# A change to a kernel

A Trainium2 kernel in raw Bass. Each change is traced through the code before it is run; then its result is given, and at the end why.

## The inputs

From the reference program:

~~~python
kernel_name = 'mk_hybrid_d2_jaxref_r8_a6b881'
~~~

The reference program's inputs, by name, type and shape:

~~~text
L0_attn_a_x: float32 [2, 1024, 128]
L0_attn_a_Wq: float32 [128, 128]
L0_attn_a_bq: float32 [128]
L0_attn_a_Wk: float32 [128, 128]
L0_attn_a_bk: float32 [128]
L0_attn_a_Wv: float32 [128, 128]
L0_attn_a_bv: float32 [128]
L0_attn_a_Wo: float32 [128, 128]
L0_attn_a_bo: float32 [128]
L0_attn_b_wqk: float32 [128, 128]
L0_attn_b_wov: float32 [128, 128]
L0_ffn_gate_w: float32 [8, 128]
L0_ffn_w1: float32 [8, 128, 128]
L0_ffn_b1: float32 [8, 128]
L0_ffn_w2: float32 [8, 128, 128]
L0_ffn_b2: float32 [8, 128]
L0_ffn_w3: float32 [8, 128, 128]
L0_ffn_b3: float32 [8, 128]
L0_ffn_sw1: float32 [256, 128]
L0_ffn_sw2: float32 [256, 128]
L0_ffn_sw3: float32 [128, 256]
L1_attn_a_Wq: float32 [128, 128]
L1_attn_a_bq: float32 [128]
L1_attn_a_Wk: float32 [128, 128]
L1_attn_a_bk: float32 [128]
L1_attn_a_Wv: float32 [128, 128]
L1_attn_a_bv: float32 [128]
L1_attn_a_Wo: float32 [128, 128]
L1_attn_a_bo: float32 [128]
L1_attn_a_pos_emb: float32 [1, 8, 125]
L1_attn_b_qA: float32 [4, 4, 4]
L1_attn_b_qS: float32 [4, 32, 32]
L1_attn_b_qb: float32 [128]
L1_attn_b_kA: float32 [4, 4, 4]
L1_attn_b_kS: float32 [4, 32, 32]
L1_attn_b_kb: float32 [128]
L1_attn_b_vA: float32 [4, 4, 4]
L1_attn_b_vS: float32 [4, 32, 32]
L1_attn_b_vb: float32 [128]
L1_attn_b_oA: float32 [4, 4, 4]
L1_attn_b_oS: float32 [4, 32, 32]
L1_attn_b_ob: float32 [128]
L1_attn_b_g1: float32 [128]
L1_attn_b_b1: float32 [128]
L1_attn_b_g2: float32 [128]
L1_attn_b_b2: float32 [128]
L1_ffn_Wqkv: float32 [6, 128, 3072]
L1_ffn_q_scale: float32 [6, 64]
L1_ffn_k_scale: float32 [6, 64]
L1_ffn_Wo: float32 [6, 1024, 128]
L1_ffn_ln_g: float32 [6, 128]
L1_ffn_ln_b: float32 [6, 128]
L1_ffn_W1: float32 [6, 128, 682]
L1_ffn_b1: float32 [6, 682]
L1_ffn_W2: float32 [6, 341, 128]
L1_ffn_b2: float32 [6, 128]
~~~

## The kernel

This version passes the check below. Parts that the changes do not touch are left out, as marked.

~~~python
from contextlib import ExitStack
import numpy as np
import concourse.bass as bass
from concourse import mybir
F32 = mybir.dt.float32
BF16 = mybir.dt.bfloat16
ALU = mybir.AluOpType
ACT = mybir.ActivationFunctionType
AX = mybir.AxisListType.X
P = 128
B, L, D = 2, 1024, 128
NT = B * L // P
TB = L // P
NG = NT // 4
EPS = 1e-5
NEG = -3.0e38
FAR = -1.0e25
A_WIN, A_H, A_DH = 64, 16, 8
E_N, I_SH = 8, 256
H, DH = 16, 8
DEPTH, LH, LD, LW = 6, 16, 64, 32
INNER = LH * LD
HID = int(D * 4 * 2 / 3)
HCH = [128, 128, HID - 256]
HALF = LD // 2
def over(ap, axis, shape):
    return ap.unsqueeze(axis).to_broadcast(shape)
class Chain:
    def __init__(self, engine, sem):
        self.engine, self.sem, self.n = engine, sem, 0
    def step(self, instruction):
        self.n += 1
        instruction.then_inc(self.sem, 1)
    def wait(self):
        self.engine.wait_ge(self.sem, self.n)
def build(nc, t, out):
    ctx = ExitStack()
    with ctx:
        te, ve, ac, gp, sp = nc.tensor, nc.vector, nc.scalar, nc.gpsimd, nc.sync
        every = []
        def signals(names):
            made = [ctx.enter_context(nc.semaphore(n)) for n in names.split()]
            every.extend(made)
# ... lines 44 to 49 stand in the diff
        PS = ctx.enter_context(nc.psum_tensor("PS", [P, 8, 512], F32))
        def flat(a, b):
            return PS[:, a:b, :].rearrange("p a b -> p (a b)")
        X = sb("X", P, NT, D)
        ident = sb("ident", P, P)
        XNT = sb("XNT", P, A_WIN + NT * P)
        XN = sb("XN", P, NT, D)
        xn4 = sb("xn4", P, 2, 4, D)
        xT4 = sb("xT4", P, 2, 4 * P)
        stats = sb("stats", P, 2, 4, 6)
# ... lines 60 to 65 stand in the diff
            nc.all_engine_barrier(sems_to_clear=range(low, high + 1))
            V.n = G.n = 0
        def row(name, n):
            return t[name].rearrange("(a n) -> a n", a=1).to_broadcast([P, n])
        def column(name):
            return t[name].rearrange("(n a) -> n a", a=1)
        def load(*pairs):
            for dst, src in pairs:
                sp.dma_start(dst, src).then_inc(loaded, 16)
# ... lines 75 to 80 stand in the diff
                m = ve.bn_stats(stats[:, par, j, :], src[:, 4 * g + j, :])
            V.step(m)
            V.wait()
# ... lines 84 to 86 left out
            V.wait()
            ve.tensor_scalar(rstd[:, par, :], meanvar[:, par, :, 1], EPS, None, ALU.add).then_inc(var_out)
        def norm_root(g):
            gp.wait_ge(var_out, g + 1)
            gp.tensor_tensor(rstd[:, g % 2, :], rstd[:, g % 2, :], minus_half[:, 0:4], ALU.pow).then_inc(rstd_out)
        def norm_apply(g, src, xn, turned=True, affine=None):
            par = g % 2
            ve.wait_ge(rstd_out, g + 1)
            if turned and g >= 2:
                ve.wait_ge(turn_mm, g - 1)
            V.wait()
# ... lines 98 to 100 left out
            if affine is not None:
                gain, shift = affine
                V.step(m)
                V.wait()
                V.step(ve.tensor_tensor(xn, xn, over(gain[:, :], 1, [P, 4, D]), ALU.mult))
                V.wait()
# ... lines 107 to 122 left out
        def begin():
            sp.dma_start(X[:, :, :], t["x"].rearrange("b (i p) d -> p (b i) d", p=P)).then_inc(loaded, 16)
            sp.dma_start(ident[:, :], t["ident"]).then_inc(loaded, 16)
            G.step(gp.memset(minus_half[:, :], -0.5))
            G.step(gp.memset(XNT[:, 0:A_WIN], 0.0))
            G.wait()
# ... lines 129 to 132 left out
        def window_attention():
            with ExitStack() as own:
                def sl(name, *shape):
                    return own.enter_context(nc.sbuf_tensor("a_" + name, list(shape), F32))
                W_K, VR = A_WIN + P, 4
                wq, wk, wv, wo = (sl(n, P, D) for n in ("wq", "wk", "wv", "wo"))
                bq, bk = sl("bq", P, 1), sl("bk", P, 1)
                bv, bo = sl("bv", P, D), sl("bo", P, D)
                headmask = sl("headmask", P, 4)
                qT = sl("qT", P, 2, P)
                kT = sl("kT", P, W_K)
                kTm = sl("kTm", P, 2, 4, W_K)
                vc = sl("vc", P, VR, 2, A_H, A_DH + 1)
                S = sl("S", P, 2, A_H, P)
# ... lines 147 to 150 left out
                G.wait()
                for dst, src in ((wq[:, :], t["a_wqT"]), (wk[:, :], t["a_wkT"]), (wv[:, :], t["a_wvT"]), (wo[:, :], t["a_woT"]),
                                 (headmask[:, :], t["a_headmask"]), (bq[:, :], column("a_bq")), (bk[:, :], column("a_bk")),
                                 (bv[:, :], row("a_bv", D)), (bo[:, :], row("a_bo", D))):
# ... lines 155 to 160 stand in the diff
                    def project_v(i):
                        if i >= 1:
# ... lines 163 to 175 left out
                    def scores(i, k):
# ... lines 177 to 181 left out
                        for c in range(2):
                            for g in (2 * k, 2 * k + 1):
                                rows = slice(32 * g, 32 * g + 32)
# ... lines 185 to 298 left out
                def dve():
# ... lines 300 to 307 left out
                    def softmax(i, k):
# ... lines 309 to 318 left out
                        ve.tensor_tensor(S[:, i % 2, 8 * k:8 * k + 8, :], banks, over(m8, 2, [P, 8, P]), ALU.subtract).then_inc(sub_out)
                    def divide(i):
# ... lines 321 to 323 left out
                        V.wait()
# ... lines 325 to 350 left out
                def pool():
                    for g in range(NG):
                        norm_root(g)
                    for i in range(NT):
# ... lines 355 to 360 left out
                        if i == 1:
                            gp.wait_ge(xn_out, NG)
                            gp.tensor_tensor(X[:, :, :], X[:, :, :], over(bo[:, :], 1, [P, NT, D]), ALU.add).then_inc(bias_out)
# ... lines 364 to 370 left out
        gate_out, scores_out, mask_out, hin_out, sg_out, y_out, y3_out, zadd_out = signals(
            "f_gate_out f_scores_out f_mask_out f_hin_out f_sg_out f_y_out f_y3_out f_zadd_out")
        x3m_out, tree_out = signals("f_x3m_out f_tree_out")
        def mixture(tag):
# ... lines 375 to 387 stand in the diff
                gt, eq = sl("gt", P, NT, E_N * E_N), sl("eq", P, NT, E_N * E_N)
# ... lines 389 to 404 stand in the diff
                    def turn(i):
                        for n, bank in ((0, 6), (1, 5)):
# ... lines 407 to 414 left out
                    def up(i):
# ... lines 416 to 424 left out
                        te.matmul(PS[:, 4, :], xt(i), sw12[:, :], start=True, stop=True).then_inc(up_mm)
# ... lines 426 to 493 left out
                def dve():
# ... lines 495 to 534 left out
                    def down(i):
# ... lines 536 to 538 left out
                        for n, bank in ((0, 7), (1, 5)):
                            ve.wait_ge(y_mm, 2 * i + n + 1)
                            ve.tensor_tensor(y[:, 4 * n:4 * n + 4, :], PS[:, bank, :].rearrange("p (e d) -> p e d", e=4),
                                             b2[:, 4 * n:4 * n + 4, :], ALU.add).then_inc(y_out)
# ... lines 543 to 550 left out
                    for g in range(NG):
                        ve.wait_ge(gate_mm, g + 1)
                        ve.tensor_copy(sc[:, 4 * g:4 * g + 4, :], PS[:, 1 + g, 0:4 * E_N].rearrange("p (j e) -> p j e", j=4)).then_inc(gate_out)
                    ve.wait_ge(gate_out, NG)
                    scores()
                    for i in range(NT + 1):
                        if i:
                            ve.wait_ge(z_mm, i)
                            ve.tensor_tensor(X[:, i - 1, :], PS[:, 4, I_SH:I_SH + D], X[:, i - 1, :], ALU.add).then_inc(zadd_out)
# ... lines 560 to 566 left out
                def pool():
                    for g in range(NG):
                        norm_root(g)
                    for i in range(NT + 1):
                        if i < NT:
# ... lines 572 to 574 left out
                            G.wait()
                            gp.tensor_tensor(x, x, over(mask[:, i, :], 2, [P, E_N, D]), ALU.mult).then_inc(x3m_out)
                        if i:
                            y = y8[:, (i - 1) % 2, :, :]
                            gp.wait_ge(y3_out, i)
                            for n in (4, 2, 1):
                                G.step(gp.tensor_tensor(y[:, 0:n, :], y[:, 0:n, :], y[:, n:2 * n, :], ALU.add))
                                G.wait()
# ... lines 583 to 589 left out
        q_mm, xv_mm, s_mm, s_turn, out_mm = signals("b_q_mm b_xv_mm b_s_mm b_s_turn b_out_mm")
        exp1_out, pT1_out, QT_out, XV_out, nmx_out, rs_out, oadd_out = signals(
            "b_exp_out b_pT_out b_QT_out b_XV_out b_nmx_out b_rs_out b_add_out")
        def causal_attention():
# ... lines 594 to 607 stand in the diff
                    return [(0, min(4, blocks(i)))] + ([(4, blocks(i))] if blocks(i) > 4 else [])
                def turns(i):
                    return sum(len(halves(j)) for j in range(i))
                def pe():
                    def scores(i):
# ... lines 613 to 615 left out
                        for n, (lo, hi) in enumerate(halves(i)):
                            at = A_WIN + (i // TB) * L + lo * P
# ... lines 618 to 637 left out
                    for g in range(NG):
# ... lines 639 to 642 left out
                        te.matmul(PS[:, 1 + g % 2, :], wqk[:, :], kept_T(g), start=True, stop=True).then_inc(q_mm)
                        for j in range(4):
                            at = A_WIN + (4 * g + j) * P
# ... lines 646 to 686 left out
                def dve():
                    def maximum(i):
# ... lines 689 to 693 left out
                        V.wait()
                        V.step(ve.tensor_reduce(mx[:, k:k + 1], seen[:, 0:width], AX, ALU.max))
                        V.wait()
# ... lines 697 to 736 left out
            return ap.rearrange("p (i h) -> p i h", h=H)
        def cope_attention():
# ... lines 739 to 748 stand in the diff
                tab = sl("tab", P, 2, 3, P)
                gates = sl("gates", P, 2, 2, P)
                w1, w2 = sl("w1", P, 2, 2, P), sl("w2", P, 2, 2, P)
# ... lines 752 to 762 stand in the diff
                    for g in range(NG):
                        norm_turn(g, xn4[:, g % 2, :, :])
# ... lines 765 to 770 left out
                def act():
# ... lines 772 to 777 left out
                    ac.activation(gates[:, :, :, :], dots[:, :, :, :], ACT.Tanh, scale=float(DH) ** -0.5 / 2).then_inc(tanh_out)
                    ac.wait_ge(logit_out, 1)
                    ac.activation(dots[:, :, :, :], dots[:, :, :, :], ACT.Exp).then_inc(prob_out)
                def dve():
                    scale, two = float(DH) ** -0.5, [P, 2, 2, P]
                    def then(m):
                        V.step(m)
                        V.wait()
                    norm_stats(0, X)
                    for g in range(NG):
# ... lines 788 to 791 left out
                        ve.tensor_tensor(group(qkv, g), PS[:, 1:5, 0:3 * D], over(bqkv[:, :], 1, [P, 4, 3 * D]), ALU.add).then_inc(qkv_out)
# ... lines 793 to 859 left out
                def pool_out():
                    for g in range(NG):
                        gp.tensor_tensor(group(X, g), group(X, g), over(bo[:, :], 1, [P, 4, D]), ALU.add).then_inc(bias_in)
# ... lines 863 to 872 left out
        kv_mm, kv_out, lq_mm, lq_out, lo_mm, lo_out = signals("d_kv_mm d_kv_out d_q_mm d_q_out d_o_mm d_o_out")
        def linear_attention():
            f, S4 = 4, D // 4
            with ExitStack() as own:
# ... lines 877 to 886 stand in the diff
                prod, prod2 = sl("prod", P, TB, D), sl("prod2", P, TB, D)
# ... lines 888 to 902 stand in the diff
                def turn_copies(mm):
# ... lines 904 to 911 left out
                def biased(to, bank_cols, bias, out_sem):
                    ve.tensor_tensor(to, bank_cols, over(bias, 1, [P, 4, D]), ALU.add).then_inc(out_sem)
# ... lines 914 to 924 left out
                def dve_keys_values():
                    for m4, n in enumerate("qkvo"):
                        shape = [P, f, S4]
                        for k in range(f):
                            to = (ws[n] if k == 0 else tmp)[:, :].rearrange("p (j l) -> p j l", j=f)
# ... lines 930 to 968 left out
                def dve_attend():
                    at = np.float32(np.pi / 2) * np.arange(1, B + 1, dtype=np.float32) / np.float32(B)
# ... lines 971 to 973 left out
                    for s in range(2):
                        for k in range(2):
                            then(ve.tensor_tensor(prod[:, :, :], q[:, TB * s:TB * (s + 1), :], kv[:, TB * k:TB * (k + 1), 0:D], ALU.mult))
                            to = heads(dots[:, s, k, :])
# ... lines 978 to 1027 left out
        rq_out, rk_out, ssr_out, ss_out, rn_out, ms_out, rsum_out, y_add = signals(
            "l_rq_out l_rk_out l_ssr_out l_ss_out l_rn_out l_sub_out l_rsum_out l_y_add")
        aq_out, ak_out, qr_out, kr_out, halo_out, pn_out, rot_out = signals("l_aq_out l_ak_out l_qr_out l_kr_out l_halo_out l_pn_out l_rot_out")
# ... lines 1031 to 1037 stand in the diff
                def sl(name, *shape, dtype=F32):
# ... lines 1039 to 1054 stand in the diff
                QR, KR = sl("QR", P, 2, LH, LD), sl("KR", P, 2, LH, LD)
                UQ, UK = sl("UQ", P, LH, LD), sl("UK", P, LH, LD)
                qT = sl("qT", P, 8, P)
                kT = sl("kT", P, 8, LW + 2 * P)
                Vt = sl("Vt", P, 2, INNER)
# ... lines 1060 to 1065 left out
                xsh, xnorm = sl("xsh", P, 2, 4, D), xn4[:, 0, :, :]
                xnT = xn4[:, 1, :, :].rearrange("p j d -> p (j d)")
                fst, fmv, frs, fmid, fneg = sl("fst", P, 4, 6), sl("fmv", P, 4, 2), sl("frs", P, 4), sl("fmid", P, 4), sl("fneg", P, 4)
# ... lines 1069 to 1082 stand in the diff
                    return g if r == 0 and 0 <= g < FG else None
                def past(s, k):
                    return max(0, min(FG, (s - k) // 4 + 1))
                def at_ge(engine, sem, value):
                    if value > 0:
                        engine.wait_ge(sem, value)
                def layer(n):
                    return n // NT
                def slot(n):
                    return LW + P * (n % 2)
                def pe():
# ... lines 1094 to 1097 left out
                    def scores(n):
# ... lines 1099 to 1106 left out
                        first = 1 if n % TB else 0
# ... lines 1108 to 1110 left out
                        lo = slot(n) - LW
# ... lines 1112 to 1119 left out
                    def tile_T(n):
                        return XST[:, (n % NT) * P:(n % NT + 1) * P]
                    def weights(n, a, b):
                        return wqkv[:, layer(n) % 2, a:b]
# ... lines 1124 to 1130 stand in the diff
                        for b in range(2):
                            te.matmul(PS[:, b, :], tile_T(n), weights(n, b * 512, (b + 1) * 512), start=True, stop=True).then_inc(q_pr)
                    def project_k(n):
# ... lines 1134 to 1136 left out
                        for b in range(2):
                            te.matmul(PS[:, 2 + b, :], tile_T(n), weights(n, INNER + b * 512, INNER + (b + 1) * 512), start=True, stop=True).then_inc(k_pr)
# ... lines 1139 to 1150 left out
                    def values(n):
                        te.wait_ge(v_spread, 160 * (n + 1))
# ... lines 1153 to 1188 left out
                        to_bank(4, [xnorm[:, j, :] for j in range(4)]).then_inc(n_turn)
                    def up(s, g, c):
# ... lines 1191 to 1197 stand in the diff
                        elif c == 1:
                            te.wait_ge(y_add, min(s, NL))
                        te.matmul(PS[0:n, bank, :], w1[:, l % 2, HID + c * P:HID + c * P + n], xnT[:, :], start=True, stop=True)
                        te.matmul(PS[0:n, bank + 1, :], w1[:, l % 2, c * P:c * P + n], xnT[:, :], start=True, stop=True).then_inc(f_up)
                    def down(s, g):
                        te.wait_ge(h_out, 3 * g + 3)
                        te.wait_ge(ms_out, 2 * min(s + 1, NL))
                        for j in range(4):
                            for c, n in enumerate((P, P, HCH[2] + 1)):
                                m = te.matmul(PS[:, 4, j * D:(j + 1) * D], hT[0:n, c, j * P:(j + 1) * P], w2[0:n, g // NG % 2, c, :],
                                              start=(c == 0), stop=(c == 2))
# ... lines 1209 to 1214 stand in the diff
                        turn_x(g)
                    for s in range(-2, 4 * FG + 8):
# ... lines 1217 to 1247 left out
                def act():
# ... lines 1249 to 1269 left out
                    def values_out(n):
                        ac.wait_ge(val_mm, n + 1)
                        at_ge(ac, ot_turn, 2 * n)
                        for r in range(2):
                            ac.copy(O[:, :, r, :], PS[:, 6 + r, :].rearrange("p (c d) -> p c d", d=LD)).then_inc(ov_out)
# ... lines 1275 to 1279 left out
                    def copy_v(n):
                        ac.wait_ge(v_pr, n + 1)
                        at_ge(ac, v_spread, 160 * n)
                        ac.copy(Vt[:, n % 2, :], flat(0, 2)).then_inc(V_out)
                    def turned(n, c):
                        for b in range(2):
# ... lines 1286 to 1289 left out
                            lo = slot(n)
                            dst = kT[:, 4 * b:4 * b + 4, lo:lo + P] if c else qT[:, 4 * b:4 * b + 4, :]
                            ac.copy(dst, PS[:, 2 * c + b, :].rearrange("p (c q) -> p c q", c=4)).then_inc(r_copy)
                    def copy_x(count, g):
# ... lines 1294 to 1298 left out
                        ac.copy(XST[64:, g * 512 + 1:g * 512 + 1 + n], PS[64:, 4, 0:n]).then_inc(XST_out)
                    def normalise(g):
                        ac.wait_ge(fmid_out, g + 1)
                        at_ge(ac, n_turn, g)
                        for j in range(4):
                            m = ac.activation(xnorm[:, j, :], xsh[:, g % 2, j, :], ACT.Identity, scale=frs[:, j:j + 1], bias=fmid[:, j:j + 1])
                        m.then_inc(xnorm_out)
# ... lines 1306 to 1312 stand in the diff
                        n, at = HCH[c], 3 * g + c
                        ac.wait_ge(f_up, at + 1)
                        at_ge(ac, h_out, at - 1)
                        ac.activation(gl[0:n, at % 2, :], PS[0:n, UP[c], :], ACT.Gelu, bias=b1[0:n, g // NG % 2, 1, c:c + 1]).then_inc(gelu_out)
# ... lines 1317 to 1357 left out
                def dve():
                    def softmax(n):
# ... lines 1360 to 1366 left out
                        ve.tensor_tensor(Pm[:, n % 2, :, 0, :], banks[0], over(mx[:, 0, :], 2, [P, 8, 2 * LW]), ALU.subtract).then_inc(ms_out)
                        V.wait()
                        ve.tensor_tensor(Pm[:, n % 2, :, 1, :], banks[1], over(mx[:, 1, :], 2, [P, 8, 2 * LW]), ALU.subtract).then_inc(ms_out)
                    def rotate(n, c):
# ... lines 1371 to 1377 left out
                        for b in range(2):
                            ve.wait_ge(sq_out, 4 * n + 2 * c + b + 1)
                            src = PS[:, 2 * c + b, :].rearrange("p (h d) -> p h d", d=LD)
                            heads = slice(8 * b, 8 * b + 8)
                            ve.tensor_tensor(R[:, n % 2, heads, :], src, over(rot[:, par, 2 * c, i, :], 1, [P, 8, LD]), ALU.mult)
                            for k in range(2):
                                lo, hi = k * HALF, (1 - k) * HALF
# ... lines 1385 to 1387 left out
                    def sums(n):
                        ve.wait_ge(e_out, 2 * n + 2)
                        V.wait()
                        V.step(ve.tensor_reduce(sm[:, :], Pm[:, n % 2, :, :, :].rearrange("p c r k -> p (c r) k"), AX, ALU.add))
                        V.wait()
                        at_ge(ve, pn_out, n)
                        ve.reciprocal(rs[:, :], sm[:, :]).then_inc(rsum_out)
                    def square_sums(n):
                        for c in range(2):
                            ve.wait_ge(sq_out, 4 * n + 2 * c + 2)
                            ve.tensor_reduce(sums2[:, c * LH:(c + 1) * LH, 0], sq[:, c, :].rearrange("p (h d) -> p h d", d=LD), AX, ALU.add).then_inc(ssr_out)
# ... lines 1399 to 1401 left out
                        ve.tensor_reduce(ssq[:, :], sums2[:, :, :], AX, ALU.max).then_inc(ss_out)
# ... lines 1403 to 1410 left out
                    def statistics(g):
                        ve.wait_ge(shifted, 64 * (g // 2 + 1) + 48 * ((g + 1) // 2))
                        V.wait()
# ... lines 1414 to 1417 left out
                        V.wait()
# ... lines 1419 to 1421 left out
                        V.wait()
                        ve.tensor_tensor(fneg[:, :], zero[:, :], fmv[:, :, 0], ALU.subtract)
                        ve.tensor_tensor(frs[:, :], fmv[:, :, 1], eps[:, :], ALU.add).then_inc(fvar_out)
# ... lines 1425 to 1428 left out
                    def gate(g, c):
                        n, at = HCH[c], 3 * g + c
                        ve.wait_ge(gelu_out, at + 1)
# ... lines 1432 to 1434 left out
                    def down_add(g):
# ... lines 1436 to 1439 left out
                        if g >= FG - NG:
                            ve.wait_ge(f_add, g + 1)
                            V.step(ve.tensor_tensor(group(X, g % NG), group(X, g % NG), yg, ALU.add))
                    norm_stats(0, X)
                    for g in range(NG):
# ... lines 1445 to 1450 stand in the diff
                            rotate(s + 2, 0)
# ... lines 1452 to 1470 left out
                def pool():
                    def last_roots(n):
# ... lines 1473 to 1477 left out
                        G.wait()
                        G.step(gp.tensor_tensor(itm[:, :], itm[:, :], ssq[:, :], ALU.mult))
                        G.wait()
                        G.step(gp.tensor_scalar(itm[:, :], itm[:, :], -0.5, 1.5, ALU.mult, ALU.add))
                        G.wait()
                        gp.tensor_tensor(r, itm[:, :], y0[:, :], ALU.mult).then_inc(rn_out)
                    def scale_k(n):
# ... lines 1485 to 1487 left out
                        gp.tensor_tensor(kr, kr, over(rn[:, n % 2, LH:], 2, [P, LH, LD]), ALU.mult).then_inc(kr_out)
                    def scale_q(n):
# ... lines 1490 to 1492 left out
                        gp.tensor_tensor(qr, qr, over(rn[:, n % 2, 0:LH], 2, [P, LH, LD]), ALU.mult).then_inc(qr_out)
# ... lines 1494 to 1505 left out
                    def normalise_weights(n):
                        pm = Pm[:, n % 2, :, :, :].rearrange("p c r k -> p (c r) k")
                        gp.wait_ge(rsum_out, n + 1)
                        gp.tensor_tensor(pm, pm, over(rs[:, :], 2, [P, 16, 2 * LW]), ALU.mult).then_inc(pn_out)
                    def root(g):
                        gp.wait_ge(fvar_out, g + 1)
# ... lines 1512 to 1518 stand in the diff
                            for k in range(2):
                                lo, hi = k * HALF, (1 - k) * HALF
# ... lines 1521 to 1528 stand in the diff
                            last_roots(s + 1)
# ... lines 1530 to 1540 left out
                        if measured is not None:
                            root(measured)
# ... lines 1543 to 1572 stand in the diff
                        for r in range(2):
                            cols = Vt[:, n % 2, r * 512:(r + 1) * 512].rearrange("p (c d) -> p c d", d=LD)
                            before = Vt[:, (n - 1) % 2, r * 512:(r + 1) * 512].rearrange("p (c d) -> p c d", d=LD)
                            sp.dma_start(V2[64 * r:64 * r + LW, 0, :, :], before[P - LW:P]).then_inc(v_spread, 16)
                            sp.dma_start(V2[64 * r + LW:64 * r + 64, 0, :, :], cols[0:LW]).then_inc(v_spread, 16)
                            for w in range(1, 4):
                                sp.dma_start(V2[64 * r:64 * r + 64, w, :, :], cols[LW * (w - 1):LW * (w + 1)]).then_inc(v_spread, 16)
                    def shift(g):
                        par, tiles = g % 2, slice(4 * (g % NG), 4 * (g % NG) + 4)
                        sp.wait_ge(y_add, 4 * g + 4)
                        at_ge(sp, xnorm_out, g)
                        sp.dma_start(xsh[:, par, :, 0:D // 2], Y[:, tiles, 0:D // 2]).then_inc(shifted, 16)
                        sp.dma_start(xsh[1:P, par, :, D // 2:], Y[0:P - 1, tiles, D // 2:]).then_inc(shifted, 16)
                        inner = slice(tiles.start, tiles.stop - 1)
                        sp.dma_start(xsh[0:1, par, 1:, D // 2:], Y[P - 1:P, inner, D // 2:]).then_inc(shifted, 16)
# ... lines 1588 to 1597 stand in the diff
                        done = phase(s, 4)
# ... lines 1599 to 1605 stand in the diff
                                load_rotary(l)
                            if i == 2:
                                if l >= 2:
                                    sp.wait_ge(v_pr, NT * (l - 1))
                                    sp.wait_ge(out_pr, NT * (l - 1))
# ... lines 1611 to 1613 left out
                            if i == 9:
                                if l >= 2:
                                    sp.wait_ge(f_down, NG * (l - 1))
# ... lines 1617 to 1624 left out
        window_attention()
        mixture("f_")
# ... lines 1627 to 1632 stand in the diff
        sp.dma_start(out.rearrange("b (i p) d -> p (b i) d", p=P), X[:, :, :]).then_inc(loaded, 16)
        sp.wait_ge(loaded, 16)
def tables():
# ... lines 1636 to 1641 left out
    half = np.arange(0, LD, 2, dtype=f)
# ... lines 1643 to 1652 left out
    first = allowed & ((np.arange(P)[:, None] >= LW) | (k >= LW))
# ... lines 1654 to 1668 left out
        for part in "ASb":
# ... lines 1670 to 1680 left out
    for n, src in (("wqkv", "Wqkv"), ("wo", "Wo"), ("qs", "q_scale"), ("ks", "k_scale")):
        w = a[f"L1_ffn_{src}"]
        arrays[f"l_{n}"] = w
    for n, src in (("w1", "W1"), ("b1", "b1"), ("w2", "W2"), ("b2", "b2"), ("g", "ln_g"), ("b", "ln_b")):
# ... lines 1685 to 1693 left out
~~~

## The check

Each version is built for the chip and then run in the instruction-level simulator with its race detector on. The run must end, and the outputs must be finite and agree with the reference within bounds. A version can fail by a data race, a semaphore race, a deadlock, NaN or inf, wrong values, a read of memory that it has not written, or a refusal by the build. The simulator fills memory that was never written with NaN and refuses most reads of bytes that still belong to an earlier tile.

## Change 1, to the kernel above

~~~diff
--- before.py
+++ after.py
@@ -44,6 +44,7 @@
             return made
         def sb(name, *shape):
             return ctx.enter_context(nc.sbuf_tensor(name, list(shape), F32))
+        early_in, w_attn, w_rot, w_ffn = (ctx.enter_context(nc.semaphore(n)) for n in ("early_in", "l_w_attn", "l_w_rot", "l_w_ffn"))
         dve_own, pool_own, loaded = signals("dve_own pool_own loaded")
         var_out, rstd_out, xn_out, turn_mm, xT_out, xT_free = signals("var_out rstd_out xn_out turn_mm xT_out xT_free")
         V, G = Chain(ve, dve_own), Chain(gp, pool_own)
@@ -60,6 +61,29 @@
         meanvar = sb("meanvar", P, 2, 4, 2)
         rstd = sb("rstd", P, 2, 4)
         minus_half = sb("minus_half", P, 2 * H)
+        wqkv = sb("l_wqkv", P, 2, 3 * INNER)
+        wo = sb("l_wo", P, 2, LH // 2, D)
+        w1 = sb("l_w1", P, 2, 2 * HID)
+        w2 = sb("l_w2", P, 2, 3, D)
+        b1 = sb("l_b1", P, 2, 2, 3)
+        lng, lnb = sb("l_lng", P, 2, 1), sb("l_lnb", P, 2, 1)
+        qs, ks = sb("l_qs", P, 2, LD), sb("l_ks", P, 2, LD)
+        rot = sb("l_rot", P, 2, 4, TB, LD)
+        mask = ctx.enter_context(nc.sbuf_tensor("l_mask", [P, 2, 2 * LW], BF16))
+        ident_b = ctx.enter_context(nc.sbuf_tensor("ident_b", [P, P], BF16))
+        d_fact, d_blocks = sb("d_fact", P, 4, 4, 4), sb("d_blocks", P, 4, 4, D // 4)
+        d_bias, d_gain = sb("d_bias", P, 4, D), sb("d_gain", P, 4, D)
+        first = ctx.enter_context(ExitStack())
+        def se(name, *shape):
+            return first.enter_context(nc.sbuf_tensor(name, list(shape), F32))
+        f_gate = se("f_gate", P, E_N)
+        f_w13, f_w2 = se("f_w13", P, 2, E_N, D), se("f_w2", P, E_N, D)
+        f_b1, f_b2, f_b3 = (se(n, P, E_N, D) for n in ("f_b1", "f_b2", "f_b3"))
+        f_sw12, f_sw3 = se("f_sw12", P, 2 * I_SH), se("f_sw3", P, 2, D)
+        f_lower = se("f_lower", P, E_N, E_N)
+        b_wqk, b_wov, b_future = se("b_wqk", P, D), se("b_wov", P, D), se("b_future", P, P)
+        c_w, c_bqkv = se("c_w", P, 3 * D), se("c_bqkv", P, 3 * D)
+        c_wo, c_bo, c_pos = se("c_wo", P, D), se("c_bo", P, D), se("c_pos_rows", P, DH, 3)
         def fence():
             low, high = every[0].num, every[-1].num
             assert [s.num for s in every] == list(range(low, high + 1))
@@ -75,6 +99,60 @@
             sp.wait_ge(loaded, 16 * len(pairs))
         def group(src, g):
             return src[:, 4 * g:4 * g + 4, :]
+        def load_attention(l, k):
+            if k < 12:
+                part = slice(k * 256, (k + 1) * 256)
+                sp.dma_start(wqkv[:, l % 2, part], t["l_wqkv"][l % DEPTH][:, part]).then_inc(w_attn, 16)
+            else:
+                half = slice((k - 12) * 4, (k - 11) * 4)
+                sp.dma_start(wo[:, l % 2, half, :], t["l_wo"][l % DEPTH].rearrange("(c p) d -> p c d", p=P)[:, half, :]).then_inc(w_attn, 16)
+        def load_rotary(l):
+            par, m = l % 2, l % DEPTH
+            for r in range(4):
+                sp.dma_start(rot[:, par, r, :, :], t["l_rot"][r].rearrange("(i p) d -> p i d", p=P)).then_inc(w_rot, 16)
+            sp.dma_start(qs[:, par, :], t["l_qs"][m:m + 1, :].to_broadcast([P, LD])).then_inc(w_rot, 16)
+            sp.dma_start(ks[:, par, :], t["l_ks"][m:m + 1, :].to_broadcast([P, LD])).then_inc(w_rot, 16)
+        def load_ffn(l):
+            par, m = l % 2, l % DEPTH
+            sp.dma_start(w1[:, par, :], t["l_w1"][m]).then_inc(w_ffn, 16)
+            for c, n in enumerate(HCH):
+                sp.dma_start(w2[0:n, par, c, :], t["l_w2"][m, c * P:c * P + n, :]).then_inc(w_ffn, 16)
+                for k in range(2):
+                    at = k * HID + c * P
+                    sp.dma_start(b1[0:n, par, k, c:c + 1], t["l_b1"][m, at:at + n].rearrange("(p c) -> p c", c=1)).then_inc(w_ffn, 16)
+            sp.dma_start(w2[HCH[2]:HCH[2] + 1, par, 2, :], t["l_b2"][m:m + 1, :]).then_inc(w_ffn, 16)
+            sp.dma_start(lng[:, par, :], t["l_g"][m].rearrange("(p c) -> p c", c=1)).then_inc(w_ffn, 16)
+            sp.dma_start(lnb[:, par, :], t["l_b"][m].rearrange("(p c) -> p c", c=1)).then_inc(w_ffn, 16)
+        def load_early():
+            def spread(name):
+                return t[name].rearrange("e d -> (e d)").rearrange("(a n) -> a n", a=1).to_broadcast([P, E_N * D])
+            pairs = [(f_gate[:, :], t["f_gateT"]), (f_w13[:, 0, :, :], t["f_w1T"].rearrange("e d h -> d e h")),
+                     (f_w13[:, 1, :, :], t["f_w3T"].rearrange("e d h -> d e h")), (f_w2[:, :, :], t["f_w2T"].rearrange("e h d -> h e d")),
+                     (f_b1[:, :, :].rearrange("p e d -> p (e d)"), spread("f_b1")),
+                     (f_b2[:, :, :].rearrange("p e d -> p (e d)"), spread("f_b2")),
+                     (f_b3[:, :, :].rearrange("p e d -> p (e d)"), spread("f_b3")),
+                     (f_sw12[:, :], t["f_sw12T"]), (f_sw3[:, :, :], t["f_sw3T"].rearrange("(c p) d -> p c d", p=P)),
+                     (f_lower[:, :, :].rearrange("p a b -> p (a b)"), row("f_lower", E_N * E_N)),
+                     (b_wqk[:, :], t["b_wqk"]), (b_wov[:, :], t["b_wov"]), (b_future[:, :], t["b_future"])]
+            pairs += [(c_w[:, n * D:(n + 1) * D], t[("c_wq", "c_wk", "c_wv")[n]]) for n in range(3)]
+            pairs += [(c_bqkv[:, n * D:(n + 1) * D], row(("c_bq", "c_bk", "c_bv")[n], D)) for n in range(3)]
+            pairs += [(c_wo[:, :], t["c_wo"]), (c_bo[:, :], row("c_bo", D))]
+            pairs += [(c_pos[:, d, :], t["c_pos"][0, d:d + 1, 0:3].to_broadcast([P, 3])) for d in range(DH)]
+            pairs += [(mask[:, :, :], t["l_mask"]), (ident_b[:, :], t["ident_b"])]
+            for m4, n in enumerate("qkvo"):
+                for i in range(4):
+                    rows = slice(i * (D // 4), (i + 1) * (D // 4))
+                    pairs += [(d_blocks[rows, m4, :, :], t[f"d_{n}S"].rearrange("n k l -> k n l")),
+                              (d_fact[rows, m4, :, :], t[f"d_{n}A"][:, i:i + 1, :].rearrange("n i j -> i n j").to_broadcast([D // 4, 4, 4]))]
+                pairs.append((d_bias[:, m4, :], row(f"d_{n}b", D)))
+            pairs += [(d_gain[:, k, :], row(n, D)) for k, n in enumerate(("d_g1", "d_b1", "d_g2", "d_b2"))]
+            for to, src in pairs:
+                sp.dma_start(to, src).then_inc(early_in, 16)
+            load_rotary(0)
+            for k in range(14):
+                load_attention(0, k)
+            load_ffn(0)
+            sp.wait_ge(early_in, 16 * len(pairs))
         def norm_stats(g, src):
             par = g % 2
             for j in range(4):
@@ -155,6 +233,7 @@
                     sp.dma_start(dst, src).then_inc(loaded, 16)
                 sp.wait_ge(loaded, 16 * 11)
                 fence()
+                load_early()
                 def xw(i, a, b):
                     return XNT[:, i * P + a:i * P + b]
                 def pe():
@@ -375,13 +454,8 @@
             with ExitStack() as own:
                 def sl(name, *shape):
                     return own.enter_context(nc.sbuf_tensor(tag + name, list(shape), F32))
-                gate = sl("gate", P, E_N)
-                w13 = sl("w13", P, 2, E_N, D)
-                w2 = sl("w2", P, E_N, D)
-                b1, b2, b3 = (sl(n, P, E_N, D) for n in ("b1", "b2", "b3"))
-                sw12 = sl("sw12", P, 2 * I_SH)
-                sw3 = sl("sw3", P, 2, D)
-                lower = sl("lower", P, E_N, E_N)
+                gate, w13, w2, sw12, sw3, lower = f_gate, f_w13, f_w2, f_sw12, f_sw3, f_lower
+                b1, b2, b3 = f_b1, f_b2, f_b3
                 sc = sl("sc", P, NT, E_N)
                 mask = sl("mask", P, NT, E_N)
                 r1 = sl("r1", P, NT)
@@ -389,16 +463,6 @@
                 hin, x3 = sl("hin", P, 2, E_N, D), sl("x3", P, 2, E_N, D)
                 hT, y8 = sl("hT", P, E_N, D), sl("y8", P, 2, E_N, D)
                 sg, sT = sl("sg", P, I_SH), sl("sT", P, I_SH)
-                def spread(name):
-                    return t[name].rearrange("e d -> (e d)").rearrange("(a n) -> a n", a=1).to_broadcast([P, E_N * D])
-                load((gate[:, :], t["f_gateT"]), (w13[:, 0, :, :], t["f_w1T"].rearrange("e d h -> d e h")),
-                     (w13[:, 1, :, :], t["f_w3T"].rearrange("e d h -> d e h")), (w2[:, :, :], t["f_w2T"].rearrange("e h d -> h e d")),
-                     (b1[:, :, :].rearrange("p e d -> p (e d)"), spread("f_b1")),
-                     (b2[:, :, :].rearrange("p e d -> p (e d)"), spread("f_b2")),
-                     (b3[:, :, :].rearrange("p e d -> p (e d)"), spread("f_b3")),
-                     (sw12[:, :], t["f_sw12T"]), (sw3[:, :, :], t["f_sw3T"].rearrange("(c p) d -> p c d", p=P)),
-                     (lower[:, :, :].rearrange("p a b -> p (a b)"), row("f_lower", E_N * E_N)))
-                fence()
                 def xt(i):
                     return XNT[:, A_WIN + i * P:A_WIN + (i + 1) * P]
                 def pe():
@@ -594,14 +658,11 @@
             with ExitStack() as own:
                 def sl(name, *shape):
                     return own.enter_context(nc.sbuf_tensor("b_" + name, list(shape), F32))
-                wqk, wov = sl("wqk", P, D), sl("wov", P, D)
-                future = sl("future", P, P)
+                wqk, wov, future = b_wqk, b_wov, b_future
                 QT = sl("QT", P, NT * P)
                 XV = sl("XV", P, NT, D)
                 S, pT = sl("S", P, 2, L), sl("pT", P, 2, L)
                 mx, nmx, sm, rs = (sl(n, P, 4) for n in ("mx", "nmx", "sm", "rs"))
-                load((wqk[:, :], t["b_wqk"]), (wov[:, :], t["b_wov"]), (future[:, :], t["b_future"]))
-                fence()
                 def blocks(i):
                     return i % TB + 1
                 def halves(i):
@@ -739,10 +800,7 @@
             with ExitStack() as own:
                 def sl(name, *shape):
                     return own.enter_context(nc.sbuf_tensor("c_" + name, list(shape), F32))
-                w = sl("w", P, 3 * D)
-                bqkv = sl("bqkv", P, 3 * D)
-                wo, bo = sl("wo", P, D), sl("bo", P, D)
-                pos_rows = sl("pos_rows", P, DH, 3)
+                w, bqkv, wo, bo, pos_rows = c_w, c_bqkv, c_wo, c_bo, c_pos
                 qkv = sl("qkv", P, NT, 3 * D)
                 prod, prod2 = sl("prod", P, TB, D), sl("prod2", P, TB, D)
                 dots = sl("dots", P, 2, 2, P)
@@ -752,11 +810,6 @@
                 d1, d2 = sl("d1", P, 2, P), sl("d2", P, 2, P)
                 mx = sl("mx", P, 2, P)
                 att = sl("att", P, NT, D)
-                load(*[(w[:, n * D:(n + 1) * D], t[("c_wq", "c_wk", "c_wv")[n]]) for n in range(3)],
-                     *[(bqkv[:, n * D:(n + 1) * D], row(("c_bq", "c_bk", "c_bv")[n], D)) for n in range(3)],
-                     (wo[:, :], t["c_wo"]), (bo[:, :], row("c_bo", D)),
-                     *[(pos_rows[:, d, :], t["c_pos"][0, d:d + 1, 0:3].to_broadcast([P, 3])) for d in range(DH)])
-                fence()
                 def part(s, n):
                     return qkv[:, TB * s:TB * (s + 1), n * D:(n + 1) * D]
                 def pe():
@@ -877,10 +930,9 @@
                 def sl(name, *shape):
                     return own.enter_context(nc.sbuf_tensor("d_" + name, list(shape), F32))
                 ws = {n: sl("w" + n, P, D) for n in "qkvo"}
-                bs = {n: sl("b" + n, P, D) for n in "qkvo"}
-                fact = sl("fact", P, 4, f, f)
-                blocks = sl("blocks", P, 4, f, S4)
-                g1, b1, g2, b2 = (sl(n, P, D) for n in ("g1", "b1", "g2", "b2"))
+                bs = {n: d_bias[:, m4, :] for m4, n in enumerate("qkvo")}
+                fact, blocks = d_fact, d_blocks
+                g1, b1, g2, b2 = (d_gain[:, k, :] for k in range(4))
                 tmp = sl("tmp", P, D)
                 q, kv = sl("q", P, NT, D), sl("kv", P, NT, 2 * D)
                 QN = sl("QN", P, NT, D)
@@ -888,15 +940,6 @@
                 dots = sl("dots", P, 2, 2, P)
                 den = sl("den", P, 2, P)
                 att = sl("att", P, NT, D)
-                pairs = []
-                for m4, n in enumerate("qkvo"):
-                    for i in range(f):
-                        lo = i * S4
-                        pairs += [(blocks[lo:lo + S4, m4, :, :], t[f"d_{n}S"].rearrange("n k l -> k n l")),
-                                  (fact[lo:lo + S4, m4, :, :], t[f"d_{n}A"][:, i:i + 1, :].rearrange("n i j -> i n j").to_broadcast([S4, f, f]))]
-                    pairs.append((bs[n][:, :], row(f"d_{n}b", D)))
-                load(*pairs, *[(b[:, :], row(n, D)) for b, n in ((g1, "d_g1"), (b1, "d_b1"), (g2, "d_g2"), (b2, "d_b2"))])
-                fence()
                 def then(m):
                     V.step(m)
                     V.wait()
@@ -1031,7 +1074,7 @@
         n_turn, f_up, f_down, x_turn = signals("l_n_turn l_up_mm l_down_mm l_x_turn")
         nT_out, gelu_out, XST_out = signals("l_nT_out l_gelu_out l_XST_out")
         fvar_out, fmid_out, xnorm_out, h_out, f_add, froot_out = signals("l_fvar_out l_fmid_out l_xnorm_out l_h_out l_f_add l_froot_out")
-        v_spread, w_attn, w_rot, w_ffn, shifted = signals("l_v_spread l_w_attn l_w_rot l_w_ffn l_shifted")
+        v_spread, ready, shifted = signals("l_v_spread l_ready l_shifted")
         NL, FG = NT * DEPTH, NG * DEPTH
         def local_stack(tag):
             with ExitStack() as own:
@@ -1039,16 +1082,7 @@
                     return own.enter_context(nc.sbuf_tensor(tag + name, list(shape), dtype))
                 Y = XN
                 XST = XNT[:, A_WIN:]
-                wqkv = sl("wqkv", P, 2, 3 * INNER)
-                wo = sl("wo", P, 2, LH // 2, D)
-                w1 = sl("w1", P, 2, 2 * HID)
-                w2 = sl("w2", P, 2, 3, D)
-                b1 = sl("b1", P, 2, 2, 3)
-                lng, lnb = sl("lng", P, 2, 1), sl("lnb", P, 2, 1)
-                qs, ks = sl("qs", P, 2, LD), sl("ks", P, 2, LD)
-                rot = sl("rot", P, 2, 4, TB, LD)
-                mask = sl("mask", P, 2, 2 * LW, dtype=BF16)
-                ident_b = sl("ident_b", P, P, dtype=BF16)
+                base = 0 if tag == "l_" else DEPTH
                 sq = sl("sq", P, 2, INNER)
                 ssq, y0, itm = (sl(n, P, 2 * LH) for n in ("ssq", "y0", "itm"))
                 rn = sl("rn", P, 2, 2 * LH)
@@ -1069,14 +1103,6 @@
                 sums2 = sl("sums2", P, 2 * LH, 2)
                 zero, eps = sl("zero", P, 4), sl("eps", P, 4)
                 gl, hT = xT4, sl("hT", P, 3, 512)
-                load((mask[:, :, :], t["l_mask"]), (ident_b[:, :], t["ident_b"]))
-                for part in (XST[64:, :], xsh[0:1, :, :, :], kT[:, :, 0:LW], Vt[:, :, :]):
-                    G.step(gp.memset(part, 0.0))
-                    G.wait()
-                for part, value in ((hT[64:, 2, :], 1.0), (sums2[:, :, :], 1e-24), (zero[:, :], 0.0), (eps[:, :], EPS)):
-                    G.step(gp.memset(part, value))
-                    G.wait()
-                fence()
                 UP = (0, 4, 2)
                 def phase(s, k):
                     g, r = divmod(s - k, 4)
@@ -1124,7 +1150,7 @@
                     def project_q(n):
                         te.wait_ge(XST_out, NG * layer(n) + n % NT // 4 + 1)
                         if n % NT == 0:
-                            te.wait_ge(w_attn, 224 * (layer(n) + 1))
+                            te.wait_ge(w_attn, 224 * (base + layer(n) + 1))
                         at_ge(te, rq_out, n)
                         at_ge(te, r_copy, 4 * (n - 1))
                         at_ge(te, h_out, 3 * past(n - 3, 6) - 2)
@@ -1191,7 +1217,7 @@
                         l, n, bank = g // NG, HCH[c], UP[c]
                         if c == 0:
                             te.wait_ge(nT_out, g + 1)
-                            te.wait_ge(w_ffn, 208 * (l + 1))
+                            te.wait_ge(w_ffn, 208 * (base + l + 1))
                             te.wait_ge(V_out, min(s + 1, NL))
                             te.wait_ge(r_copy, 4 * min(s + 2, NL))
                             at_ge(te, h_out, 3 * g)
@@ -1209,6 +1235,7 @@
                         m.then_inc(f_down)
                     def turn_x(g):
                         to_bank(4, [Y[:, 4 * g + j, :] for j in range(4)]).then_inc(x_turn)
+                    te.wait_ge(ready, 1)
                     for g in range(NG):
                         te.wait_ge(xn_out, g + 1)
                         at_ge(te, XST_out, g)
@@ -1306,7 +1333,7 @@
                     def copy_norm(g):
                         l = g // NG
                         ac.wait_ge(n_turn, g + 1)
-                        ac.wait_ge(w_ffn, 208 * (l + 1))
+                        ac.wait_ge(w_ffn, 208 * (base + l + 1))
                         at_ge(ac, f_up, 3 * g)
                         ac.activation(xnT[:, :], PS[:, 4, :], ACT.Identity, scale=lng[:, l % 2, :], bias=lnb[:, l % 2, :]).then_inc(nT_out)
                     def gelu(g, c):
@@ -1445,6 +1472,7 @@
                         if g < NG - 1:
                             norm_stats(g + 1, X)
                         norm_apply(g, X, group(Y, g), turned=False)
+                    ve.wait_ge(ready, 2)
                     for s in range(-2, 4 * FG + 8):
                         widened, narrowed, measured = phase(s, 6), phase(s, 7), phase(s, 5)
                         if s + 2 < NL:
@@ -1512,7 +1540,7 @@
                         gp.tensor_tensor(frs[:, :], frs[:, :], minus_half[:, 0:4], ALU.pow).then_inc(froot_out)
                     def rotary(l):
                         par = l % 2
-                        gp.wait_ge(w_rot, 96 * (l + 1))
+                        gp.wait_ge(w_rot, 96 * (base + l + 1))
                         for r, scale in ((0, qs), (2, ks)):
                             table = rot[:, par, r, :, :]
                             gp.tensor_tensor(table, table, over(scale[:, par, :], 1, [P, TB, LD]), ALU.mult)
@@ -1521,8 +1549,18 @@
                                 table = rot[:, par, r + 1, :, lo:lo + HALF]
                                 m = gp.tensor_tensor(table, table, over(scale[:, par, hi:hi + HALF], 1, [P, TB, HALF]), ALU.mult)
                         m.then_inc(rot_out)
+                    for column in (0, L):
+                        G.step(gp.memset(XST[64:, column:column + 1], 0.0))
+                        G.wait()
+                    gp.memset(kT[:, :, 0:LW], 0.0).then_inc(ready)
                     for g in range(NG):
                         norm_root(g)
+                    gp.wait_ge(rstd_out, NG)
+                    for part, value in ((Vt[P - LW:, 1, :], 0.0), (xsh[0:1, :, :, :], 0.0), (hT[64:, 2, :], 1.0), (sums2[:, :, :], 1e-24),
+                                        (zero[:, :], 0.0)):
+                        G.step(gp.memset(part, value))
+                        G.wait()
+                    gp.memset(eps[:, :], EPS).then_inc(ready)
                     rotary(0)
                     for s in range(-2, 4 * FG + 8):
                         if 0 <= s + 1 < NL:
@@ -1543,30 +1581,6 @@
                         if s % NT == 8 and layer(s) + 1 < DEPTH:
                             rotary(layer(s) + 1)
                 def transfers():
-                    def load_attention(l, k):
-                        if k < 12:
-                            part = slice(k * 256, (k + 1) * 256)
-                            sp.dma_start(wqkv[:, l % 2, part], t["l_wqkv"][l][:, part]).then_inc(w_attn, 16)
-                        else:
-                            half = slice((k - 12) * 4, (k - 11) * 4)
-                            sp.dma_start(wo[:, l % 2, half, :], t["l_wo"][l].rearrange("(c p) d -> p c d", p=P)[:, half, :]).then_inc(w_attn, 16)
-                    def load_rotary(l):
-                        par = l % 2
-                        for r in range(4):
-                            sp.dma_start(rot[:, par, r, :, :], t["l_rot"][r].rearrange("(i p) d -> p i d", p=P)).then_inc(w_rot, 16)
-                        sp.dma_start(qs[:, par, :], t["l_qs"][l:l + 1, :].to_broadcast([P, LD])).then_inc(w_rot, 16)
-                        sp.dma_start(ks[:, par, :], t["l_ks"][l:l + 1, :].to_broadcast([P, LD])).then_inc(w_rot, 16)
-                    def load_ffn(l):
-                        par = l % 2
-                        sp.dma_start(w1[:, par, :], t["l_w1"][l]).then_inc(w_ffn, 16)
-                        for c, n in enumerate(HCH):
-                            sp.dma_start(w2[0:n, par, c, :], t["l_w2"][l, c * P:c * P + n, :]).then_inc(w_ffn, 16)
-                            for k in range(2):
-                                at = k * HID + c * P
-                                sp.dma_start(b1[0:n, par, k, c:c + 1], t["l_b1"][l, at:at + n].rearrange("(p c) -> p c", c=1)).then_inc(w_ffn, 16)
-                        sp.dma_start(w2[HCH[2]:HCH[2] + 1, par, 2, :], t["l_b2"][l:l + 1, :]).then_inc(w_ffn, 16)
-                        sp.dma_start(lng[:, par, :], t["l_g"][l].rearrange("(p c) -> p c", c=1)).then_inc(w_ffn, 16)
-                        sp.dma_start(lnb[:, par, :], t["l_b"][l].rearrange("(p c) -> p c", c=1)).then_inc(w_ffn, 16)
                     def spread_v(n):
                         sp.wait_ge(V_out, n + 1)
                         at_ge(sp, val_mm, n)
@@ -1588,10 +1602,7 @@
                         if par == 0:
                             last = tiles.stop - 1
                             sp.dma_start(xsh[0:1, 1, 0, D // 2:], Y[P - 1:P, last, D // 2:]).then_inc(shifted, 16)
-                    load_rotary(0)
-                    for k in range(14):
-                        load_attention(0, k)
-                    load_ffn(0)
+                    sp.wait_ge(ready, 2)
                     for s in range(-2, 4 * FG + 8):
                         if 0 <= s < NL:
                             spread_v(s)
@@ -1599,7 +1610,7 @@
                         if done is not None:
                             shift(done)
                         l, i = layer(s) + 1, s % NT
-                        if 0 <= s and l < DEPTH:
+                        if 0 <= s and (l < DEPTH or l == DEPTH and base == 0):
                             if i == 1:
                                 if l >= 2:
                                     sp.wait_ge(rk_out, NT * (l - 1))
@@ -1627,6 +1638,7 @@
         causal_attention()
         mixture("g_")
         cope_attention()
+        first.close()
         local_stack("l_")
         linear_attention()
         local_stack("m_")
~~~

### Trace

1. Hunks in order.
- H1: new semaphores `early_in, w_attn, w_rot, w_ffn`, created outside `signals`, before `dve_own`.
- H2: persistent SBUF tiles (`wqkv` to `rot`, BF16 `mask` and `ident_b`, `d_*`), and a `first` stack with the `f_*`, `b_*`, `c_*` weights.
- H3: `load_attention`, `load_rotary`, `load_ffn` move to build level with `l % DEPTH`; `load_early` is new.
- H4: the window phase calls `load_early()` after its fence.
- H5-H12: mixture, causal, cope and linear lose their tiles, loads and opening fences.
- H13-H15: `ready` replaces three signals; local tiles, loads, memsets and opening fence go; `base` appears.
- H16-H20: waits on `w_attn` and `w_ffn` gain `base`; `te` waits `ready` 1, `ve` waits `ready` 2.
- H21-H22: `w_rot` gains `base`; Pool memsets move into `pool()`.
- H23-H25: SP waits `ready` 2; loads of l == 6 are added when `base == 0`.
- H26: `first.close()` after cope.

2. Does the fence clear the new DMA semaphores while loads are pending? It clears `every[0].num` to `every[-1].num`. The four are not appended to `every` and are allocated before its first member, so the range stays consecutive and excludes them. `ready` is inside `every` and starts each stack at 0 if the previous phase's end clears it.

3. Space, in bytes per partition. Old persistent tiles: 8192+512+8448+8192+4096+4096+192+64+32+128 = 33952. New persistent: 24576+8192+5456+3072+48+16+1024+16384+512 = 59280, plus `d_*` 256+2048+2048+2048 = 6400; sum 99632. The `first` group: mixture 27936, causal 1536, cope 4192, sum 33664. During the early phases 133296 is fixed, leaving about 79,500 of about 208 KiB. Cope's printed tiles come to about 56 KB (`qkv` 24576, `prod` pair 8192, `att` 8192, the rest smaller); mixture's about 40 KB. The local stack grows only by the 6400 of `d_*`, because `first` is closed. Its printed tiles give roughly 99632+65600, with `V2`, `Pm`, `O` and others in omitted lines. The total cannot be formed exactly; a rough estimate stays below the limit.

4. Counts. `load_early` issues 13+3+3+2+8+2+36+4 = 71 early DMAs and waits `16 * len(pairs)` = 1136, the full total, so no partial count is trusted. The Trainium skill's page "DMA: Bandwidth & Descriptors" says only the full increments prove that data has landed; that holds here. Per layer: attention 14*16 = 224, rotary 6*16 = 96, ffn (1+9+3)*16 = 208, matching the constants.

5. Who makes the `f_*` bytes visible to the engines in mixture? SP waits `early_in` inside the window phase. The closing barrier of that phase is in omitted lines. Is there one? In the passing code `sp.dma_start(out..., X)` follows `local_stack("m_")` directly, and SP formerly wrote mixture's reused bytes straight after window. Both need all engines joined at a phase's end. Whether that join also clears semaphores is not printed; without a clear, `xn_out` would be stale after the removed fences. This remains the unseen premise.

6. Final wait: `sp.wait_ge(loaded, 16)`. The window wait reaches 16*11 (2 in `begin`, 9 weights) and the kept fence clears it. No later `loaded` increment exists, so the output DMA alone reaches 16.

7. Layer 6 prefetch in `l_`. At s = 81, l = 6, i = 1: SP waits `rk_out` 80, then reloads `rot`, `qs`, `ks` at par 0, last used by layer 4. At s = 82 it waits `v_pr` and `out_pr` 80 before `wqkv` and `wo`, par 0. At s = 89 it waits `f_down` 20, the end of layer 4's ffn, before `w1`, `w2`, `b1`, `lng`. `m = l % DEPTH` = 0 selects layer 0's source. The waits are the formula's next trip: at s = 25 for l = 2 it waits 16 tiles and 4 groups. At s = 96, l = 7, neither condition holds.

8. Second stack: `base` = 6. Layer 0 waits 224*7, 96*7 and 208*7; loads 0 to 6 supply exactly seven. In `m_`, l = 1..5 supply 8 to 12. `rotary(0)` scales the freshly reloaded table: in `l_`, Pool's `layer(s) + 1 < DEPTH` stops before l = 6, so it is not scaled twice. Could layer 6's increments satisfy a wait for layer 5? `te` waits 224*6 at n = 80, while SP's s = 82 loads follow `spread_v(82)`, which needs `V_out` 83. The count cannot be met early.

9. XST: the old memset zeroed all of `XST[64:, :]`; the new one only columns 0 and L. `copy_x` writes from `g*512+1` over n columns; its n is omitted. With 512, 511, 512, 511 the columns 1..1023 and 1025..2047 are covered, leaving just 0 and 1024. Columns never overlap the memsets unless a write reached column 1024, which would already have destroyed the batch boundary. `te` waits `ready` 1 before reading, and both column memsets pass `G.wait()` before the kT memset that signals.

10. `kT[:, :, 0:LW]`: ACT writes start at `slot(n)` = 32 or 160, disjoint. Scores on `te` come after `ready` 1. The halo copy has omitted lines, but refills this strip only after tile 1's keys exist, downstream of `te`.

11. `Vt`: only `Vt[P-LW:, 1, :]` is zeroed. The single unwritten read is `before` in `spread_v(0)`, index (0-1)%2 = 1, rows 96..127: exactly that strip. SP waits `ready` 2 first. ACT's `copy_v(1)` overwrites slot 1 after `v_spread` 160, which comes from SP after `ready` 2, so it is ordered.

12. `xsh[0:1]`: shift DMAs are behind SP's `ready` 2; row 0 of par 0, tile 0, second half stays zero. `hT[64:, 2, :]` = 1.0 is overwritten on rows 64..84 by DVE after its `ready` 2, and row 85 stays for the bias. `sums2`, `zero`, `eps` are first touched in DVE's loop, after that same wait. All five memsets in the loop before `eps` are stepped and waited.

13. Could `ready` deadlock? Pool signals 1 before any dependency. It then needs `var_out` up to 4 and its own `rstd_out` 4. DVE's four `norm_stats` and `norm_apply(..., turned=False)` calls precede its `ready` 2 wait and need only `rstd_out`. The loop is open. Both `ready` increments come from Pool, with `rstd_out` waits between them.

14. Names: `bs[n]` and `g1` are now APs, and APs are indexed elsewhere (`cols[0:LW]`). Mixture's and cope's assignments to `w2`, `b1`, `mask`, `wo` are function locals, so `load_early` and the local stack see the build-level tiles. `for column in (0, L)` shadows the helper only inside Pool's function. Memsets start at partitions 64, 96 or 0.

15. Mixture "g_" now reuses `f_*` tiles without a reload. Printed uses read `b2` and `sw12` only; in-place writes go to `x`, `y` and `X`. A mutation in omitted lines is not shown.

16. `first.close()` follows cope, so local tiles reuse those bytes; same-phase-end joining orders them, and each is written before use per steps 9-12.

17. Weighing: no printed line shows a fault. The riskiest new access is the layer 6 prefetch into par 0 during layer 5, closed by `sp.wait_ge(out_pr, NT * (l - 1))` and its siblings. Residual risks are the unseen phase-end clear, unseen weight mutation and exact local space. The forecast is a pass.

Verdict before the run: it passes the check (chance of passing: 80 in 100).

### Result

The version passed the check. It also gave the right result on a Trainium2 chip.

## Why change 1 passed

A near version failed with a data race:

~~~text
RaceCondition: Serialization hazard (Pool instruction with Q7 core 6 writing SBUF partitions 96-111 then Pool instruction with Q7 core 0 writing SBUF partitions 96-111): the earlier instruction is Pool instruction #248 and engine Pool is only synchronized with Pool instructions through #246 when the current instruction issues; two Q7 cores both reading, or both writing, the same 16 SBUF partitions at the same time can corrupt data and hang the Pool engine (seen on trn2 hardware). Make the Pool engine wait for the earlier instruction's completion before it issues the current one.
Earlier instruction:
[cut]
~~~

From that version to this one:

~~~diff
--- before.py
+++ after.py
@@ -1556,4 +1556,5 @@
                     for g in range(NG):
                         norm_root(g)
+                    gp.wait_ge(rstd_out, NG)
                     for part, value in ((Vt[P - LW:, 1, :], 0.0), (xsh[0:1, :, :, :], 0.0), (hT[64:, 2, :], 1.0), (sums2[:, :, :], 1e-24),
                                         (zero[:, :], 0.0)):
~~~

The weakest place is in `pool()`, where `norm_root(NG - 1)` is followed by the memset of `Vt[P - LW:, 1, :]`. The pow writes `rstd` from partition 0, so its core 6 covers 96-111. The memset starts at partition 96, so its core 0 covers the same 96-111. The deciding rule comes from the message: two Q7 cores must not write the same 16 partitions at once, so Pool must wait for the earlier instruction's completion. The Trainium skill's "GPSIMD Engine Reference" agrees that consecutive Pool instructions are no barrier between cores.

The pow increments `rstd_out`, and `gp.wait_ge(rstd_out, NG)` holds the memset until all four have finished.

The near version lacks only that line. The message does not name its operands, but #248 is likely the fourth pow. Its "through #246" fits: DVE signals `var_out` 4 after `norm_apply` has waited for `rstd_out` 2, the second pow, which leaves the third and fourth uncovered. The later memsets also change start partition (0, then 64, then 0), and the `G.wait()` after each of them but the last, `eps`, keeps them apart. The version passed the check and gave the right result on a chip.

The trace in hindsight. The forecast was right, but no step tested the overlap of Q7 cores. Step 13 notes "`rstd_out` waits between them" for deadlock only, step 14 lists "partitions 64, 96 or 0" without mapping cores, and step 17 names the layer 6 prefetch as riskiest.

False: step 1, "H26: `first.close()`"; the diff has 25 hunks and that is the 25th. The labels of step 1 slip from "H5-H12" on: the mixture, causal, cope and linear hunks are 5 to 11, hunk 12 is the one that adds `ready`, and every later label is one too high. Step 7, "at s = 25 for l = 2 it waits 16 tiles and 4 groups"; at s = 25 only `f_down` 4 is waited for, `rk_out` 16 comes at s = 17, and `v_pr` and `out_pr` 16 at s = 18.

Steps 3, 5, 9, 10 and 15 rested on left-out lines. The pass settles that space, the joins at phase ends and the reused weights suffice.

To carry over. When memsets move from a fenced setup into a running Pool stream, compare the start partition of each with those of the Pool instructions before it, not only the nearest.
